# A change to a kernel

A Trainium2 kernel in raw Bass. Each change is traced through the code before it is run; then its result is given, and at the end why.

## The kernel

This version passes the check below.

~~~python
import concourse.bass as bass
from concourse import mybir
from contextlib import ExitStack
import numpy as np
class Signal:
    def __init__(self, handle, unit=1):
        self.handle, self.unit, self.value = handle, unit, 0
    def give(self):
        self.value += self.unit
        return self, self.value
class Queue:
    def __init__(self, signal):
        self.steps, self.signal = [], signal
    def do(self, make, *marks, signal=None, quiet=False):
        mark = None if quiet else (signal or self.signal).give()
        self.steps.append((make, marks, mark))
        return mark
    def emit(self, engine):
        reached = {}
        for make, marks, mark in self.steps:
            for sig, value in marks:
                if reached.get(sig.handle.name, 0) < value:
                    engine.wait_ge(sig.handle, value)
                    reached[sig.handle.name] = value
            instruction = make(engine)
            if mark is not None:
                instruction.then_inc(mark[0].handle, mark[0].unit)
def recurrent_gated_moe(nc: bass.Bass, x, w13t, w2t, router_wt, router_b, gate_wt, gate_b_row, state_wt, input_wt,
                        state_b, input_b, rec_at, out_wt, out_b_row, ln_w, ln_b, out):
    f32, f16, bf16, i32, u32 = (mybir.dt.float32, mybir.dt.float16, mybir.dt.bfloat16, mybir.dt.int32,
                                mybir.dt.uint32)
    ALU, ACT, AX = mybir.AluOpType, mybir.ActivationFunctionType, mybir.AxisListType
    P = 128
    T, D = x.shape
    KD = D // P
    NT = T // P
    E = router_wt.shape[2]
    NE = w13t.shape[1]
    N = rec_at.shape[0]
    F = w2t.shape[0]
    TOPK = 4
    ROUTE_SCALE = 2.5
    EPS = 1e-5
    BT = 4
    NB = NT // BT
    BW = BT * P
    G = P // N
    L = 16
    C = BW // L
    SEQS = 2
    XS, WS = 16.0, 64.0
    DESCALE = 1.0 / (XS * WS)
    ctx = ExitStack()
    with ctx:
        def sb(name, shape, dt=f32):
            return ctx.enter_context(nc.sbuf_tensor(name, shape, dt))
        def pb(name, shape, dt=f32):
            return ctx.enter_context(nc.psum_tensor(name, shape, dt))
        def sem(name, unit=1):
            return Signal(ctx.enter_context(nc.semaphore(name)), unit)
        x_sb = sb("x_sb", [P, NT, D])
        xn_f = sb("xn_f", [P, BT, D])
        mix_sb = sb("mix_sb", [P, NT, D])
        y_sb = sb("y_sb", [P, NT, D])
        xT = sb("xT", [P, 2, KD, T], f16)
        xn_parts = sb("xn_parts", [P, 2, BT, D], f16)
        zn_f = sb("zn_f", [P, BT, D])
        zn_parts = sb("zn_parts", [P, 2, BT, D], f16)
        zT = sb("zT", [P, 2, KD, BW], f16)
        stats = sb("stats", [P, NT, 6])
        mean_var = sb("mean_var", [P, NT, 2])
        var2 = sb("var2", [P, 2, NT])
        root2 = sb("root2", [P, 2, NT])
        newton = sb("newton", [P, 2, NT])
        rstd2 = sb("rstd2", [P, 2, NT])
        ident_f = sb("ident_f", [P, P])
        ident_h = sb("ident_h", [P, P], f16)
        shift_f = sb("shift_f", [P, P])
        ones_col = sb("ones_col", [P, 1])
        ones_row3 = sb("ones_row3", [3, P], bf16)
        lnw_sb = sb("lnw_sb", [P, KD])
        lnb_sb = sb("lnb_sb", [P, KD])
        router_f = sb("router_f", [P, KD, E])
        router_p = sb("router_p", [P, 2, KD, E], f16)
        router_bias = sb("router_bias", [P, E])
        gate_f = sb("gate_f", [P, KD, D])
        gate_p = sb("gate_p", [P, 2, KD, D], f16)
        state_f = sb("state_f", [P, 2, KD, N])
        state_sum = sb("state_sum", [P, KD, N])
        state_rep = sb("state_rep", [P, KD, G, N])
        state_w = sb("state_w", [P, KD, N])
        state_pad = sb("state_pad", [P, 2, KD, 2 * P - N], f16)
        sbias = sb("sbias", [P, 2])
        state_bias = sb("state_bias", [P, 1])
        rec_bd = sb("rec_bd", [P, P])
        outw_p = sb("outw_p", [P, 2, G, D], f16)
        bias_rows = sb("bias_rows", [3, 2, D], bf16)
        scores = sb("scores", [P, NT, E])
        iota_e = sb("iota_e", [P, E])
        comb = sb("comb", [P, NT, E])
        norm = sb("norm", [P, NT])
        w_stage = sb("w_stage", [P, 2, KD * 2 * F + D])
        w_part = sb("w_part", [P, 2, 2, KD * 2 * F + D], f16)
        silu_f = zn_f[:, :, :].rearrange("p (s b) d -> p s (b d)", s=2)
        h_f = zn_parts[:, :, :, :].bitcast(f32).rearrange("p s b d -> p s (b d)")
        h_p = xn_parts[:, :, :, :].rearrange("p s (i b) d -> p s i (b d)", i=2)
        u_sb = sb("u_sb", [P, C, L])
        H = [sb(f"H{i}", [P, C, L]) for i in range(2)]
        H_p = sb("H_p", [P, 2, C, L], f16)
        start = [sb(f"start{i}", [P, C]) for i in range(2)]
        differ = sb("differ", [P, C])
        differ_max = sb("differ_max", [P, 1])
        flag = sb("flag", [1, 1], i32)
        bank = [pb(f"bank{i}", [P, 512]) for i in range(8)]
        scratch, at = y_sb[:, :, :].rearrange("p n d -> p (n d)"), [0]
        def part_of_y(width, pattern=None, dt=f32, rows=P, **dims):
            v = scratch[0:rows, at[0]:at[0] + width]
            at[0] += width
            v = v if dt is f32 else v.bitcast(dt)
            return v.rearrange(pattern, **dims) if pattern else v
        bias_in = part_of_y(2 * D, "p (b d) -> p b d", rows=1, b=2)
        bias_f = part_of_y(2 * D, "p (b d) -> p b d", rows=1, b=2)
        bias_part = part_of_y(3 * D, "p (j b d) -> p j b d", dt=bf16, rows=1, j=3, b=2)
        outw_f = part_of_y(D)
        outw_c = part_of_y(D, "p (i d) -> p i d", dt=f16, i=2)
        biased = part_of_y(NT * E, "p (n e) -> p n e", e=E)
        top8 = part_of_y(NT * 8, "p (n e) -> p n e", e=8)
        idx8 = part_of_y(NT * 8, "p (n e) -> p n e", dt=u32, e=8)
        idx_f = part_of_y(NT * TOPK, "p (n e) -> p n e", e=TOPK)
        onehot = part_of_y(NT * E, "p (n e) -> p n e", e=E)
        s_pe, s_act, s_dve, s_pool = sem("pe_done"), sem("act_done"), sem("dve_done"), sem("pool_done")
        pe, act, dve, pool, sync = Queue(s_pe), Queue(s_act), Queue(s_dve), Queue(s_pool), Queue(None)
        def load(dst, src, name, *marks, queue=None):
            return (queue or sync).do(lambda e: e.dma_start(dst, src), *marks, signal=sem(name, 16))
        XL = 4
        x_view = x.rearrange("(n p) d -> p n d", p=P)
        x_in = [load(x_sb[:, n:n + XL, :], x_view[:, n:n + XL, :], f"x_in{n}") for n in range(0, NT, XL)]
        lnw_in = load(lnw_sb[:, :], ln_w, "lnw_in", queue=act)
        lnb_in = load(lnb_sb[:, :], ln_b, "lnb_in", queue=act)
        router_in = load(router_f[:, :, :], router_wt, "router_in", queue=act)
        gate_in = load(gate_f[:, :, :], gate_wt, "gate_in", queue=act)
        state_in = load(state_f[:, 0, :, :], state_wt, "state_in", queue=act)
        input_in = load(state_f[:, 1, :, :], input_wt, "input_in", queue=act)
        sb_in = load(sbias[:, 0:1], state_b, "sb_in", queue=act)
        ib_in = load(sbias[:, 1:2], input_b, "ib_in", queue=act)
        gb_in = load(bias_in[:, 0, :], gate_b_row, "gb_in", queue=act)
        ob_in = load(bias_in[:, 1, :], out_b_row, "ob_in", queue=act)
        rb_in = load(router_bias[:, :], router_b.broadcast_to([P, E]), "rb_in", queue=act)
        z = [pool.do(lambda e, t=t: e.memset(t, 0.0)) for t in
             (ident_f[:, :], ident_h[:, :], shift_f[:, :], rec_bd[:, :], outw_p[:, :, :, :], state_pad[:, :, :, :])]
        idf = pool.do(lambda e: e.affine_select(out=ident_f[:, :], in_=ident_f[:, :], compare_op=ALU.not_equal, fill=1.0,
                                                base=0, pattern=[[-1, P]], channel_multiplier=1), z[0])
        idh = pool.do(lambda e: e.affine_select(out=ident_h[:, :], in_=ident_h[:, :], compare_op=ALU.not_equal, fill=1.0,
                                                base=0, pattern=[[-1, P]], channel_multiplier=1), z[1])
        sh0 = pool.do(lambda e: e.affine_select(out=shift_f[:, :], in_=shift_f[:, :], compare_op=ALU.not_equal,
                                                fill=1.0, base=N, pattern=[[-1, P]], channel_multiplier=1), z[2])
        shift_ready = pool.do(lambda e: e.memset(shift_f[:, P // SEQS:P // SEQS + N], 0.0), sh0)
        ones_ready = [pool.do(lambda e: e.memset(ones_col[:, :], 1.0)), pool.do(lambda e: e.memset(ones_row3[:, :], 1.0))]
        iota_ready = pool.do(lambda e: e.iota(iota_e[:, :], pattern=[[1, E]], base=0, channel_multiplier=0,
                                              allow_small_or_imprecise_dtypes=True))
        s_bd, s_ow = sem("rec_in", 16), sem("outw_placed", 16)
        for g in range(G):
            rec_in = sync.do(lambda e, g=g: e.dma_start(rec_bd[g * N:(g + 1) * N, g * N:(g + 1) * N], rec_at), z[3],
                             signal=s_bd)
        outw_in = load(outw_f[:, :], out_wt, "outw_in", queue=act)
        WG = KD * 2 * F
        w_in, w_ready, w_used = {}, {}, {}
        def split_weights(e):
            free = w_used[e - 2] if e >= 2 else ()
            hi = act.do(lambda q: q.activation(w_part[:, e % 2, 0, :], w_stage[:, e % 2, :], ACT.Copy, scale=WS),
                        *w_in[e], *free)
            lo = dve.do(lambda q: q.scalar_tensor_tensor(out=w_part[:, e % 2, 1, :], in0=w_stage[:, e % 2, :], scalar=WS,
                                                         in1=w_part[:, e % 2, 0, :], op0=ALU.mult, op1=ALU.subtract), hi)
            w_ready[e] = (hi, lo)
        ORDER = [NE - 1] + list(range(NE - 1))
        r_hi = dve.do(lambda e: e.tensor_scalar(router_p[:, 0, :, :], router_f[:, :, :], WS, None, ALU.mult), router_in)
        r_lo = dve.do(lambda e: e.scalar_tensor_tensor(out=router_p[:, 1, :, :], in0=router_f[:, :, :], scalar=WS,
                                                       in1=router_p[:, 0, :, :], op0=ALU.mult, op1=ALU.subtract), r_hi)
        ssum = dve.do(lambda e: e.tensor_tensor(state_sum[:, :, :], state_f[:, 0, :, :], state_f[:, 1, :, :], ALU.add),
                      state_in, input_in)
        srep = dve.do(lambda e: e.tensor_copy(state_rep[:, :, :, :],
                                              state_sum[:, :, None, :].to_broadcast([P, KD, G, N])), ssum)
        MID = P - N
        for k in range(KD):
            sw = dve.do(lambda e, k=k: e.tensor_scalar(state_w[:, k, :], state_sum[:, k, :], lnw_sb[:, k:k + 1], WS,
                                                       ALU.mult, ALU.mult), ssum, lnw_in)
        sp_hi = dve.do(lambda e: e.tensor_copy(state_pad[:, 0, :, MID:P], state_w[:, :, :]), sw, z[5])
        sp_lo = dve.do(lambda e: e.tensor_tensor(state_pad[:, 1, :, MID:P], state_w[:, :, :], state_pad[:, 0, :, MID:P],
                                                 ALU.subtract), sp_hi)
        for k in range(KD):
            sb_mm = pe.do(lambda e, k=k: e.matmul(bank[7][:, 0:1], state_rep[:, k, :, :].rearrange("p g n -> p (g n)"),
                                                  lnb_sb[:, k:k + 1], start=k == 0, stop=k == KD - 1), srep, lnb_in)
        sb1 = dve.do(lambda e: e.tensor_tensor(state_bias[:, :], sbias[:, 0:1], sbias[:, 1:2], ALU.add), sb_in, ib_in)
        state_bias_ready = dve.do(lambda e: e.tensor_tensor(state_bias[:, :], state_bias[:, :], bank[7][:, 0:1], ALU.add),
                                  sb1, sb_mm)
        for k in range(KD):
            gb_mm = pe.do(lambda e, k=k: e.matmul(bank[6][0:1, 0:D], lnb_sb[:, k:k + 1], gate_f[:, k, :], start=k == 0,
                                                  stop=k == KD - 1), gate_in, lnb_in)
        b0 = dve.do(lambda e: e.tensor_tensor(bias_f[:, 0, :], bias_in[:, 0, :], bank[6][0:1, 0:D], ALU.add), gb_in, gb_mm)
        b1 = dve.do(lambda e: e.tensor_scalar(bias_f[:, 0, :], bias_f[:, 0, :], 1.0 / DESCALE, None, ALU.mult), b0)
        b2 = dve.do(lambda e: e.tensor_scalar(bias_f[:, 1, :], bias_in[:, 1, :], 1.0 / DESCALE, None, ALU.mult), ob_in)
        last = b2
        for j in range(3):
            last = dve.do(lambda e, j=j: e.tensor_copy(bias_part[:, j, :, :], bias_f[:, :, :]), b1, last)
            part = last
            if j < 2:
                last = dve.do(lambda e, j=j: e.tensor_tensor(bias_f[:, :, :], bias_f[:, :, :], bias_part[:, j, :, :],
                                                             ALU.subtract), last)
        s_br = sem("bias_rows_in", 16)
        for j in range(3):
            bias_ready = sync.do(lambda e, j=j: e.dma_start(bias_rows[j:j + 1, :, :], bias_part[:, j, :, :]), part,
                                 signal=s_br)
        for k in range(KD):
            gw = dve.do(lambda e, k=k: e.tensor_scalar(gate_f[:, k, :], gate_f[:, k, :], lnw_sb[:, k:k + 1], WS, ALU.mult,
                                                       ALU.mult), gb_mm, lnw_in)
        g_hi = dve.do(lambda e: e.tensor_copy(gate_p[:, 0, :, :], gate_f[:, :, :]), gw)
        g_lo = dve.do(lambda e: e.tensor_tensor(gate_p[:, 1, :, :], gate_f[:, :, :], gate_p[:, 0, :, :], ALU.subtract), g_hi)
        ow_hi = dve.do(lambda e: e.tensor_scalar(outw_c[:, 0, :], outw_f[:, :], WS, None, ALU.mult), outw_in)
        ow_lo = dve.do(lambda e: e.scalar_tensor_tensor(out=outw_c[:, 1, :], in0=outw_f[:, :], scalar=WS,
                                                        in1=outw_c[:, 0, :], op0=ALU.mult, op1=ALU.subtract), ow_hi)
        for g in range(G):
            outw_ready = sync.do(lambda e, g=g: e.dma_start(outw_p[g * N:(g + 1) * N, :, g, :],
                                                            outw_c[g * N:(g + 1) * N, :, :]), ow_lo, z[4], signal=s_ow)
        SB = NT // 4
        rstd_ready = []
        def norm_stats(q):
            r = slice(q * SB, (q + 1) * SB)
            for n in range(q * SB, (q + 1) * SB):
                st = dve.do(lambda e, n=n: e.bn_stats(stats[:, n, :], x_sb[:, n, :]), x_in[n // XL])
                mv = dve.do(lambda e, n=n: e.bn_aggr(mean_var[:, n, :], stats[:, n, :]), st)
            v = mean_var[:, r, 1]
            a = dve.do(lambda e: e.tensor_scalar(var2[:, 0, r], v, 1.0, EPS, ALU.mult, ALU.add), mv)
            b = dve.do(lambda e: e.tensor_scalar(var2[:, 1, r], v, 1.0 + EPS, EPS * EPS, ALU.mult, ALU.add), mv)
            s = act.do(lambda e: e.activation(root2[:, :, r], var2[:, :, r], ACT.Sqrt), a, b)
            y = dve.do(lambda e: e.reciprocal(rstd2[:, :, r], root2[:, :, r]), s)
            y = dve.do(lambda e: e.tensor_tensor(newton[:, :, r], rstd2[:, :, r], rstd2[:, :, r], ALU.mult), y)
            y = dve.do(lambda e: e.tensor_tensor(newton[:, :, r], newton[:, :, r], var2[:, :, r], ALU.mult), y)
            y = dve.do(lambda e: e.tensor_scalar(newton[:, :, r], newton[:, :, r], -0.5 * XS, 1.5 * XS, ALU.mult, ALU.add), y)
            rstd_ready.append(dve.do(lambda e: e.tensor_tensor(rstd2[:, :, r], rstd2[:, :, r], newton[:, :, r], ALU.mult), y))
        TP = [bank[0], bank[1]]
        ROUTE, U = bank[2], bank[3]
        GATE = [bank[4], bank[5]]
        bank_free = {0: None, 1: None}
        parts_free, zf_free, zT_free = (), (), {}
        xT_ready, gate_ready, tp = {}, {}, 0
        gate_bank_free = {0: (b0,), 1: ()}
        sqrt_last = None
        for q in range(4):
            norm_stats(q)
        for b in range(NB):
            ready = rstd_ready[b * BT // SB]
            for n in range(b * BT, (b + 1) * BT):
                nx = dve.do(lambda e, n=n, i=n % BT: e.tensor_scalar(xn_f[:, i, :], x_sb[:, n, :], mean_var[:, n, 0:1],
                                                           rstd2[:, 0, n:n + 1], ALU.subtract, ALU.mult),
                            ready, *zf_free)
            for n in range(b * BT, (b + 1) * BT):
                nz = dve.do(lambda e, n=n, i=n % BT: e.tensor_scalar(zn_f[:, i, :], x_sb[:, n, :], mean_var[:, n, 0:1],
                                                                     rstd2[:, 1, n:n + 1], ALU.subtract, ALU.mult),
                            ready, *zf_free)
            xh = act.do(lambda e: e.activation(xn_parts[:, 0, :, :], xn_f[:, :, :], ACT.Copy), nx, *parts_free)
            xl = pool.do(lambda e: e.tensor_tensor(xn_parts[:, 1, :, :], xn_f[:, :, :], xn_parts[:, 0, :, :],
                                                   ALU.subtract), xh)
            zh = act.do(lambda e: e.activation(zn_parts[:, 0, :, :], zn_f[:, :, :], ACT.Copy), nz)
            zl = pool.do(lambda e: e.tensor_tensor(zn_parts[:, 1, :, :], zn_f[:, :, :], zn_parts[:, 0, :, :],
                                                   ALU.subtract), zh)
            zf_free = (zl,)
            made = []
            for src, dst, hi, lo, cols in ((xn_parts, xT, xh, xl, b * BW), (zn_parts, zT, zh, zl, 0)):
                for part in range(2):
                    tb = TP[tp % 2].bitcast(f16) if False else TP[tp % 2][:, :].bitcast(f16)
                    free = bank_free[tp % 2]
                    for k in range(KD):
                        for i in range(BT):
                            t = pe.do(lambda e, k=k, i=i, part=part, tb=tb, src=src:
                                      e.transpose(tb[:, (k * BT + i) * P:(k * BT + i + 1) * P],
                                                  src[:, part, i, k * P:(k + 1) * P], ident_h[:, :]),
                                      idh, lo if part else hi, *((free,) if free else ()))
                    extra = zT_free.get(b - 1, ()) if src is zn_parts else ()
                    eng = act if part == 0 else dve
                    view = tb.rearrange("p (k t) -> p k t", k=KD)
                    d = dst[:, part, :, cols:cols + BW]
                    if eng is act:
                        ev = act.do(lambda e, d=d, view=view: e.activation(d, view, ACT.Copy), t, *extra)
                    else:
                        ev = dve.do(lambda e, d=d, view=view: e.tensor_copy(d, view), t, *extra)
                    bank_free[tp % 2] = ev
                    made.append(ev)
                    tp += 1
            parts_free = (t,)
            xT_ready[b] = made[0:2]
            for i in range(BT):
                n = b * BT + i
                for j, (pa, pw, k) in enumerate([(pa, pw, k) for k in range(KD) for pa in range(2) for pw in range(2)]):
                    rt = pe.do(lambda e, n=n, j=j, pa=pa, pw=pw, k=k:
                               e.matmul(ROUTE[:, n * E:(n + 1) * E], xT[:, pa, k, n * P:(n + 1) * P],
                                        router_p[:, pw, k, :], start=j == 0, stop=j == 2 * 2 * KD - 1), *made[0:2], r_lo)
            for k in range(KD):
                for j, (pz, pw) in enumerate(((0, 0), (0, 1), (1, 0))):
                    um = pe.do(lambda e, b=b, k=k, j=j, pz=pz, pw=pw:
                               e.matmul(U[:, :], state_pad[:, pw, k, MID - b * N:MID - b * N + P], zT[:, pz, k, :],
                                        start=b == 0 and k == 0 and j == 0, stop=b == NB - 1 and k == KD - 1 and j == 2),
                               *made[2:4], sp_lo)
            for i in range(BT):
                n = b * BT + i
                gbk = GATE[n % 2]
                for k in range(KD):
                    for pz, pw in ((0, 0), (0, 1), (1, 0)):
                        pe.do(lambda e, i=i, k=k, pz=pz, pw=pw, gbk=gbk:
                              e.matmul(gbk[:, 0:D], zT[:, pz, k, i * P:(i + 1) * P], gate_p[:, pw, k, :],
                                       start=k == 0 and pz == 0 and pw == 0, stop=False),
                              g_lo, *gate_bank_free[n % 2], quiet=True)
                gm = pe.do(lambda e, gbk=gbk: e.matmul(gbk[:, 0:D], ones_row3[:, :], bias_rows[:, 0, :], start=False,
                                                       stop=True), bias_ready, ones_ready[1])
                gs = act.do(lambda e, n=n, gbk=gbk: e.activation(mix_sb[:, n, :], gbk[:, 0:D], ACT.Sigmoid,
                                                                 scale=DESCALE), gm)
                gate_bank_free[n % 2] = (gs,)
                gate_ready[n] = gs
            zT_free[b] = (gm,)
        u_ready = act.do(lambda e: e.activation(u_sb[:, :, :].rearrange("p c j -> p (c j)"), U[:, :], ACT.Identity,
                                                bias=state_bias[:, 0:1], scale=DESCALE), um, state_bias_ready)
        sc = act.do(lambda e: e.activation(scores[:, :, :].rearrange("p n e -> p (n e)"), ROUTE[:, :], ACT.Sigmoid,
                                           scale=DESCALE), rt)
        bi = dve.do(lambda e: e.tensor_tensor(biased[:, :, :], scores[:, :, :],
                                              router_bias[:, None, :].to_broadcast([P, NT, E]), ALU.add), sc, rb_in)
        for n in range(NT):
            mx = dve.do(lambda e, n=n: e.max(top8[:, n, :], biased[:, n, :]), bi)
            ix = dve.do(lambda e, n=n: e.max_index(idx8[:, n, :], top8[:, n, :], biased[:, n, :]), mx)
        xf = dve.do(lambda e: e.tensor_copy(idx_f[:, :, :], idx8[:, :, 0:TOPK]), ix)
        m = xf
        for k in range(TOPK):
            dst = comb[:, :, :] if k == 0 else onehot[:, :, :]
            m = dve.do(lambda e, k=k, dst=dst: e.tensor_tensor(dst, idx_f[:, :, k:k + 1].to_broadcast([P, NT, E]),
                                                               iota_e[:, None, :].to_broadcast([P, NT, E]),
                                                               ALU.is_equal), m, iota_ready)
            if k:
                m = dve.do(lambda e: e.tensor_tensor(comb[:, :, :], comb[:, :, :], onehot[:, :, :], ALU.add), m)
        m = dve.do(lambda e: e.tensor_tensor(comb[:, :, :], comb[:, :, :], scores[:, :, :], ALU.mult), m)
        m = dve.do(lambda e: e.tensor_reduce(norm[:, :], comb[:, :, :], AX.X, ALU.add), m)
        m = dve.do(lambda e: e.reciprocal(norm[:, :], norm[:, :]), m)
        m = dve.do(lambda e: e.tensor_tensor(comb[:, :, :], comb[:, :, :],
                                             norm[:, :, None].to_broadcast([P, NT, E]), ALU.mult), m)
        comb_ready = dve.do(lambda e: e.tensor_scalar(comb[:, :, :], comb[:, :, :], ROUTE_SCALE / WS, None, ALU.mult), m)
        SP = [bank[6], bank[7]]
        scan_free = {0: (b0,), 1: (state_bias_ready,)}
        scan = {"tanh": None, "n": 0, "start": None}
        def scan_step(p, j):
            n = scan["n"]
            sp, first = SP[n % 2], p == 0 and j == 0
            a = pe.do(lambda e: e.matmul(sp[:, 0:C], ident_f[:, :], u_sb[:, :, j], start=True, stop=first), idf, u_ready,
                      *scan_free[n % 2])
            if not first:
                h = H[p][:, :, j - 1] if j else start[p - 1][:, :]
                a = pe.do(lambda e: e.matmul(sp[:, 0:C], rec_bd[:, :], h, start=False, stop=True), rec_in,
                          scan["tanh"] if j else scan["start"])
            t = act.do(lambda e: e.activation(H[p][:, :, j], sp[:, 0:C], ACT.Tanh), a)
            scan["tanh"] = t
            scan_free[n % 2] = (t,)
            scan["n"] += 1
        def scan_shift(p):
            n = scan["n"]
            sp = SP[n % 2]
            m = pe.do(lambda e: e.matmul(sp[:, 0:1], shift_f[:, :], H[p][:, C - 1:C, L - 1], start=True, stop=True),
                      shift_ready, scan["tanh"], *scan_free[n % 2])
            a = dve.do(lambda e: e.tensor_copy(start[p][:, 1:C], H[p][:, 0:C - 1, L - 1]), scan["tanh"])
            b = dve.do(lambda e: e.tensor_copy(start[p][:, 0:1], sp[:, 0:1]), m)
            scan_free[n % 2] = (b,)
            scan["n"] += 1
            scan["start"] = b
        def scan_check():
            n = scan["n"]
            sp = SP[n % 2]
            d = dve.do(lambda e: e.tensor_tensor(differ[:, :], start[0][:, :], start[1][:, :], ALU.not_equal), scan["start"])
            d = dve.do(lambda e: e.tensor_reduce(differ_max[:, :], differ[:, :], AX.X, ALU.add), d)
            m = pe.do(lambda e: e.matmul(sp[0:1, 0:1], differ_max[:, :], ones_col[:, :], start=True, stop=True), d,
                      ones_ready[0], *scan_free[n % 2])
            return dve.do(lambda e: e.tensor_copy(flag[:, :], sp[0:1, 0:1]), m)
        scan_work = ([lambda j=j: scan_step(0, j) for j in range(L)] + [lambda: scan_shift(0)]
                     + [lambda j=j: scan_step(1, j) for j in range(L)] + [lambda: scan_shift(1), scan_check])
        GB, UB, YB = [bank[0], bank[1]], [bank[2], bank[3]], [bank[4], bank[5]]
        gu_free = {0: (bank_free[0],) + (bank_free[1],) + (sc,), 1: (bank_free[0], bank_free[1], u_ready)}
        y_free = {0: gate_bank_free[0], 1: gate_bank_free[1]}
        ymark = {}
        h_free, hl_free = {0: (), 1: ()}, {0: (), 1: ()}
        pending = None
        units = [(oe, b) for oe in range(NE) for b in range(NB)]
        def down(unit, n, h_ready):
            oe, b = unit
            e_idx = ORDER[oe]
            s = n % 2
            for half in range(BT // 2):
                yb = YB[half % 2]
                for i2 in range(2):
                    i = half * 2 + i2
                    for j, (ph, pw) in enumerate(((0, 0), (0, 1), (1, 0))):
                        ym = pe.do(lambda e, i=i, i2=i2, j=j, ph=ph, pw=pw, yb=yb:
                                   e.matmul(yb[:, i2 * D:(i2 + 1) * D], h_p[:, s, ph, i * P:(i + 1) * P],
                                            w_part[:, oe % 2, pw, WG:WG + D], start=j == 0, stop=j == 2),
                                   *h_ready, *y_free[half % 2])
                last = None
                for i2 in range(2):
                    t = b * BT + half * 2 + i2
                    yp = yb[:, i2 * D:(i2 + 1) * D]
                    if oe == 0:
                        last = dve.do(lambda e, t=t, yp=yp: e.tensor_scalar(y_sb[:, t, :], yp, 1.0 / WS, None, ALU.mult), ym)
                    else:
                        last = dve.do(lambda e, t=t, yp=yp, c=e_idx: e.scalar_tensor_tensor(
                            out=y_sb[:, t, :], in0=yp, scalar=comb[:, t, c:c + 1], in1=y_sb[:, t, :], op0=ALU.mult,
                            op1=ALU.add), ym, comb_ready, ymark[t])
                    ymark[t] = last
                y_free[half % 2] = (last,)
            h_free[s] = (ym,)
            if b == NB - 1:
                w_used[oe] = (ym,)
        def load_w(oe):
            marks = w_ready[oe - 2] if oe >= 2 else ()
            e = ORDER[oe]
            w_in[oe] = (load(w_stage[:, oe % 2, 0:WG], w13t[:, e, :], f"w13_in{oe}x", *marks),
                        load(w_stage[:, oe % 2, WG:WG + D], w2t[:, e, :], f"w2_in{oe}x", *marks))
        load_w(0)
        split_weights(0)
        for n, (oe, b) in enumerate(units):
            if b == 1 and oe + 1 < NE:
                load_w(oe + 1)
            if b == 3 and oe + 1 < NE:
                split_weights(oe + 1)
            s = n % 2
            for half, bk in ((0, GB[s]), (1, UB[s])):
                first = True
                for k in range(KD):
                    for px, pw in ((0, 0), (0, 1), (1, 0)):
                        m = pe.do(lambda e, half=half, bk=bk, k=k, px=px, pw=pw, oe=oe, b=b, first=first:
                                  e.matmul(bk[:, :], w_part[:, oe % 2, pw, (2 * k + half) * F:(2 * k + half + 1) * F],
                                           xT[:, px, k, b * BW:(b + 1) * BW], start=first,
                                           stop=k == KD - 1 and (px, pw) == (1, 0)),
                                  *w_ready[oe], *xT_ready[b], *gu_free[s])
                        first = False
                if half == 0:
                    sg = act.do(lambda e, bk=bk, s=s: e.activation(silu_f[:, s, :], bk[:, :], ACT.Silu, scale=DESCALE), m,
                                *hl_free[s])
            hf = dve.do(lambda e, bk=bk, s=s: e.scalar_tensor_tensor(out=h_f[:, s, :], in0=bk[:, :], scalar=DESCALE,
                                                                     in1=silu_f[:, s, :], op0=ALU.mult, op1=ALU.mult),
                        m, sg)
            gu_free[s] = (hf,)
            hh = act.do(lambda e, s=s: e.activation(h_p[:, s, 0, :], h_f[:, s, :], ACT.Copy), hf, *h_free[s])
            hl = pool.do(lambda e, s=s: e.tensor_tensor(h_p[:, s, 1, :], h_f[:, s, :], h_p[:, s, 0, :], ALU.subtract), hh)
            hl_free[s] = (hl,)
            if pending:
                down(*pending)
            pending = ((oe, b), n, (hh, hl))
            if scan_work:
                last = scan_work.pop(0)()
                if not scan_work:
                    flag_ready = last
        down(*pending)
        fb = {k: ctx.enter_context(nc.semaphore(f"fb_{k}")) for k in ("sum", "state", "next", "copied")}
        def differs(eng):
            eng.wait_ge(flag_ready[0].handle, flag_ready[1])
            return eng.value_load(flag[0:1, 0:1], min_val=0, max_val=P * C)
        def take(eng, s):
            eng.wait_ge(s, 1)
            eng.sem_inc(s, -1)
        PASSES = T // SEQS // L - 1
        def fallback_pe(eng):
            v = differs(eng)
            with eng.If(v != 0):
                with eng.Fori(0, PASSES):
                    for j in range(L):
                        eng.matmul(SP[0][:, 0:C], ident_f[:, :], u_sb[:, :, j], start=True, stop=False)
                        h = H[1][:, :, j - 1] if j else start[1][:, :]
                        eng.matmul(SP[0][:, 0:C], rec_bd[:, :], h, start=False, stop=True).then_inc(fb["sum"], 1)
                        take(eng, fb["state"])
                    eng.matmul(SP[1][:, 0:1], shift_f[:, :], H[1][:, C - 1:C, L - 1], start=True, stop=True)\
                        .then_inc(fb["next"], 1)
                    take(eng, fb["copied"])
        def fallback_act(eng):
            v = differs(eng)
            with eng.If(v != 0):
                with eng.Fori(0, PASSES):
                    for j in range(L):
                        take(eng, fb["sum"])
                        eng.activation(H[1][:, :, j], SP[0][:, 0:C], ACT.Tanh).then_inc(fb["state"], 1)
        def fallback_dve(eng):
            v = differs(eng)
            with eng.If(v != 0):
                with eng.Fori(0, PASSES):
                    take(eng, fb["next"])
                    eng.tensor_copy(start[1][:, 1:C], H[1][:, 0:C - 1, L - 1])
                    eng.tensor_copy(start[1][:, 0:1], SP[1][:, 0:1]).then_inc(fb["copied"], 1)
        block = ctx.enter_context(nc.Block())
        pe2, act2, dve2, pool2, sync2 = (Queue(s_pe), Queue(s_act), Queue(s_dve), Queue(s_pool), Queue(None))
        hh = act2.do(lambda e: e.activation(H_p[:, 0, :, :], H[1][:, :, :], ACT.Copy, scale=XS), flag_ready)
        hl = dve2.do(lambda e: e.scalar_tensor_tensor(out=H_p[:, 1, :, :], in0=H[1][:, :, :], scalar=XS,
                                                      in1=H_p[:, 0, :, :], op0=ALU.mult, op1=ALU.subtract), hh)
        Hv = [H_p[:, i, :, :].rearrange("p c j -> p (c j)") for i in range(2)]
        fin_free = {0: y_free[0], 1: y_free[1]}
        s_out = sem("out_stored", 16)
        OB = [bank[4], bank[5]]
        for n in range(NT):
            ob, g, i = OB[n % 2], n // BT, n % BT
            for j, (ph, pw) in enumerate(((0, 0), (0, 1), (1, 0))):
                pe2.do(lambda e, j=j, ph=ph, pw=pw, ob=ob, g=g, i=i:
                       e.matmul(ob[:, 0:D], Hv[ph][:, i * P:(i + 1) * P], outw_p[:, pw, g, :], start=j == 0, stop=False),
                       hh, hl, outw_ready, *fin_free[n % 2], quiet=True)
            om = pe2.do(lambda e, ob=ob: e.matmul(ob[:, 0:D], ones_row3[:, :], bias_rows[:, 1, :], start=False, stop=True),
                        bias_ready)
            sg = act2.do(lambda e, n=n: e.activation(y_sb[:, n, :], y_sb[:, n, :], ACT.Silu), ymark[n])
            a = dve2.do(lambda e, n=n, ob=ob: e.scalar_tensor_tensor(out=mix_sb[:, n, :], in0=ob[:, 0:D], scalar=DESCALE,
                                                                     in1=mix_sb[:, n, :], op0=ALU.mult, op1=ALU.mult),
                        om, gate_ready[n])
            fin_free[n % 2] = (a,)
            r = dve2.do(lambda e, n=n: e.tensor_scalar(xn_f[:, n % BT, :], x_sb[:, n, :], mean_var[:, n, 0:1],
                                                       rstd2[:, 0, n:n + 1], ALU.subtract, ALU.mult))
            a = dve2.do(lambda e, n=n: e.scalar_tensor_tensor(out=mix_sb[:, n, :], in0=xn_f[:, n % BT, :], scalar=1.0 / XS,
                                                              in1=mix_sb[:, n, :], op0=ALU.mult, op1=ALU.add), a, r)
            a = pool2.do(lambda e, n=n: e.tensor_tensor(mix_sb[:, n, :], mix_sb[:, n, :], y_sb[:, n, :], ALU.mult), a, sg)
            a = pool2.do(lambda e, n=n: e.tensor_tensor(y_sb[:, n, :], mix_sb[:, n, :], x_sb[:, n, :], ALU.add), a)
            o_view = out.rearrange("(n p) d -> p n d", p=P)
            done = sync2.do(lambda e, n=n: e.dma_start(o_view[:, n, :], y_sb[:, n, :]), a, signal=s_out)
        sync2.do(lambda e: e.wait_ge(done[0].handle, done[1]), quiet=True)
        @block.tensor
        def _(eng):
            pe.emit(eng)
            fallback_pe(eng)
            pe2.emit(eng)
        @block.scalar
        def _(eng):
            act.emit(eng)
            fallback_act(eng)
            act2.emit(eng)
        @block.vector
        def _(eng):
            dve.emit(eng)
            fallback_dve(eng)
            dve2.emit(eng)
        @block.gpsimd
        def _(eng):
            pool.emit(eng)
            pool2.emit(eng)
        @block.sync
        def _(eng):
            sync.emit(eng)
            sync2.emit(eng)
def kernel(**inputs):
    import concourse.bacc as bacc
    from concourse.bass_utils import run_bass_kernel_spmd
    a = {k: np.asarray(v) for k, v in inputs.items()}
    P = 128
    B, S, D = a["L0_attn_x"].shape
    def on_partitions(w):
        return w.reshape(w.shape[0], D // P, P).transpose(2, 1, 0)
    w13 = np.concatenate([a["L0_ffn_w13"], a["L0_ffn_w13_s"][None]])
    w2 = np.concatenate([a["L0_ffn_w2"], a["L0_ffn_w2_s"][None]])
    n_e, gu, _ = w13.shape
    n = a["L0_attn_A"].shape[0]
    arrays = {
        "x": a["L0_attn_x"].reshape(B * S, D),
        "w13t": w13.reshape(n_e, gu, D // P, P).transpose(3, 0, 2, 1).reshape(P, n_e, (D // P) * gu),
        "w2t": w2.transpose(2, 0, 1),
        "router_wt": on_partitions(a["L0_ffn_gate_w"]),
        "router_b": a["L0_ffn_gate_b"][None],
        "gate_wt": on_partitions(a["L0_attn_Wg"]),
        "gate_b_row": a["L0_attn_bg"][None],
        "state_wt": on_partitions(a["L0_attn_Ws"]),
        "input_wt": on_partitions(a["L0_attn_Wi"]),
        "state_b": np.tile(a["L0_attn_bs"], P // n)[:, None],
        "input_b": np.tile(a["L0_attn_bi"], P // n)[:, None],
        "rec_at": a["L0_attn_A"].T,
        "out_wt": np.tile(a["L0_attn_Wo"].T, (P // n, 1)),
        "out_b_row": a["L0_attn_bo"][None],
        "ln_w": a["L0_attn_ln_w"].reshape(D // P, P).T,
        "ln_b": a["L0_attn_ln_b"].reshape(D // P, P).T,
    }
    arrays = {f"in_{k}": np.ascontiguousarray(v) for k, v in arrays.items()}
    nc = bacc.Bacc("TRN2", target_bir_lowering=False, num_devices=1)
    args = [nc.dram_tensor(k, v.shape, mybir.dt.from_np(v.dtype), kind="ExternalInput").ap() for k, v in arrays.items()]
    out = nc.dram_tensor("out", (B * S, D), mybir.dt.float32, kind="ExternalOutput").ap()
    recurrent_gated_moe(nc, *args, out)
    r = run_bass_kernel_spmd(nc, [arrays], core_ids=[0])
    return r.results[0]["out"].reshape(B, S, D)
~~~

## The check

Each version is built for the chip and then run in the instruction-level simulator with its race detector on. The run must end, and the outputs must be finite and agree with the reference within bounds. A version can fail by a data race, a semaphore race, a deadlock, NaN or inf, wrong values, a read of memory that it has not written, or a refusal by the build. The simulator fills memory that was never written with NaN and refuses most reads of bytes that still belong to an earlier tile.

## Change 1, to the kernel above

~~~diff
--- before.py
+++ after.py
@@ -462,7 +462,8 @@
         PASSES = T // SEQS // L - 1
         def fallback_pe(eng):
             v = differs(eng)
-            with eng.If(v != 0):
+            take(eng, fb["copied"])
+            with eng.If(v == 0):
                 with eng.Fori(0, PASSES):
                     for j in range(L):
                         eng.matmul(SP[0][:, 0:C], ident_f[:, :], u_sb[:, :, j], start=True, stop=False)
@@ -474,14 +475,16 @@
                     take(eng, fb["copied"])
         def fallback_act(eng):
             v = differs(eng)
-            with eng.If(v != 0):
+            with eng.If(v == 0):
                 with eng.Fori(0, PASSES):
                     for j in range(L):
                         take(eng, fb["sum"])
                         eng.activation(H[1][:, :, j], SP[0][:, 0:C], ACT.Tanh).then_inc(fb["state"], 1)
         def fallback_dve(eng):
             v = differs(eng)
-            with eng.If(v != 0):
+            eng.memset(start[1][:, :], 0.0)
+            eng.memset(H[1][:, :, :], 0.0).then_inc(fb["copied"], 1)
+            with eng.If(v == 0):
                 with eng.Fori(0, PASSES):
                     take(eng, fb["next"])
                     eng.tensor_copy(start[1][:, 1:C], H[1][:, 0:C - 1, L - 1])
~~~

### Trace

1. The hunks, in diff order.
 - `fallback_pe`: adds `take(eng, fb["copied"])` after `differs`, outside the If, and turns the condition into `v == 0`. Touches semaphore `fb_copied` and the later reads of `start[1]`, `H[1]`, banks 6 and 7.
 - `fallback_act`: only the condition turns. Writes `H[1][:, :, j]`, reads bank 6.
 - `fallback_dve`: memset of `start[1]` [128, C], memset of `H[1]` [128, C, 16] with `then_inc(fb["copied"], 1)`, then the turned condition.

2. Sizes. BW = 512, L = 16, C = 32. The offset `MID - b * N` fills 128 rows of U, so NB = G. T is not printed; PASSES = T // SEQS // L - 1. Start columns: 32 groups per batch block, shifted between blocks by `shift_f`, zeroed at the sequence boundary by the memset of the N columns from `P // SEQS`.

3. Can the memsets hit live readers? DVE first waits for `flag_ready`. That comes after the check matmul, after `not_equal` on `start[1]`, after `scan["start"]`, whose copy waited for the shift matmul reading `H[1]`. All scan readers of `H[1]` and `start[1]` are behind it, and so is the last tanh. Both outputs are fp32 SBUF, legal for VectorE.

4. Is the unsignalled `start[1]` memset complete when PE reads it? PE takes `copied`, raised by the following `H[1]` memset. The Trainium skill's VectorE page says the engine's queue is strict FIFO, and that a next op starts only once the pipe empties unless it is not held. It also warns that this gap is no visibility fence for a dependent neighbour. Here a whole 512-element memset stands between, and the reader waits for its completion. The order rests on in-order completion on one engine.

5. Semaphore `copied` by hand: DVE 0→1, PE waits ≥1, -1→0. Pass 1: PE runs j = 0..15, raises `next`; DVE takes it, copies twice, raises `copied` 0→1; PE takes it to 0. Could two raises stack? The second needs `next`, which PE gives only after its first take. The last pass ends at 0.

6. `sum` and `state`: PE raises `sum` to 1, ACT waits and subtracts, tanh raises `state`, PE subtracts, next j. ACT's subtraction precedes its tanh in program order, and PE's next raise waits for that tanh. No stacking at j = 0, 7 or 15.

7. Banks. Scan slots number 16+1+16+1 = 34, so the check uses SP[0], read by DVE before the flag. First fallback matmul on bank 6 follows. Tanh reads bank 6 and PE waits before overwriting. Bank 7 is read by DVE between `next` and `copied`. The down and output matmuls use banks 4 and 5.

8. Values when v is 0. `start[0]` equals `start[1]` bit for bit, so 16 steps wash out any start the scan saw. From zeros, pass 1 reproduces the `H[0]` recurrence, its shift gives `start[0]`, pass 2 reproduces the old `H[1]`, and later passes repeat it. Only PASSES passes from zero leave the last chunk of each sequence without full history, but the fixed point is reached at pass 2. Result identical.

9. Values when v is not 0: `H[1]` stays zero and is stored in `H_p`: wrong, and the DVE memset would be unordered with ACT's `hh`. Does v equal 0? Matrix values are not printed. The two-pass scan is built for that case, but it cannot be proven here.

10. After the block, `hh` on ACT reads `H[1]` waiting only for `flag_ready`. The last tanh wrote column 15 on the same engine just before, with no wait between. The skill warns that same-engine read-after-write can be stale on VectorE, and for a ScalarE accumulator output used as scale. This is a true weak point newly executed. `hh` starts with a 512-element stream, and ScalarE is strict FIFO; whether the detector flags this pair is not shown. DVE's `hl` waits for `hh`, behind the tanh in ACT order. This stays open as the main risk.

11. `v == 0` uses the same expression type as `v != 0`; all three engines branch alike, so no engine is left waiting.

12. Weighing: handshakes balance, and with a zero flag the forced recomputation lands on the same states. A nonzero flag would give wrong values; the adjacent ACT pair could give a race. The riskiest new access is PE's read of `start[1]`, closed by `take(eng, fb["copied"])`. The forecast is a pass, with those two doubts remaining.

Verdict before the run: it passes the check (chance of passing: 62 in 100).

### Result

The version failed with a data race.

~~~text
RaceCondition: Single-core race (core 0)
READ(H1) without proper synchronization with prior op WRITE(H1) which is Activation instruction #2435, but this READ is only synchronized with Activation instructions through #2434.
Prior Instruction I-6098 : ACT Activation out=[dt.float32@H1_set+15:[[512, 128], [16, 32]]] in=[dt.float32@bank6_set:[[512, 128], [1, 32]], 0, 1, 0] func=ActivationFunctionType.Tanh  update:S[fb_state]++1
Current Instruction I-6104 : ACT Activation wait:S[dve_done]>=457 out=[dt.float16@H_p_set:[[1024, 128], [1, 512]]] in=[dt.float32@H1_set:[[512, 128], [1, 512]], 0, 16, 0] func=ActivationFunctionType.Copy  update:S[act_done]++1
~~~

## Trying a fix

Step 10 found it: Activation #2435 (I-6098) is the last tanh, writing `H1_set+15`; I-6104 is `hh`, waiting only for `dve_done` 457 and ordered through #2434. ACT needs a completion that follows that tanh; DVE's first copy, behind `next`, can give one each pass.

~~~diff
--- before.py
+++ after.py
@@ -453,5 +453,5 @@
                     flag_ready = last
         down(*pending)
-        fb = {k: ctx.enter_context(nc.semaphore(f"fb_{k}")) for k in ("sum", "state", "next", "copied")}
+        fb = {k: ctx.enter_context(nc.semaphore(f"fb_{k}")) for k in ("sum", "state", "next", "copied", "seen")}
         def differs(eng):
             eng.wait_ge(flag_ready[0].handle, flag_ready[1])
@@ -481,4 +481,5 @@
                         take(eng, fb["sum"])
                         eng.activation(H[1][:, :, j], SP[0][:, 0:C], ACT.Tanh).then_inc(fb["state"], 1)
+                    take(eng, fb["seen"])
         def fallback_dve(eng):
             v = differs(eng)
@@ -488,5 +489,5 @@
                 with eng.Fori(0, PASSES):
                     take(eng, fb["next"])
-                    eng.tensor_copy(start[1][:, 1:C], H[1][:, 0:C - 1, L - 1])
+                    eng.tensor_copy(start[1][:, 1:C], H[1][:, 0:C - 1, L - 1]).then_inc(fb["seen"], 1)
                     eng.tensor_copy(start[1][:, 0:1], SP[1][:, 0:1]).then_inc(fb["copied"], 1)
         block = ctx.enter_context(nc.Block())
~~~

The chain tanh, `state`, PE, `next`, DVE copy, `seen`, ACT now puts every tanh before `hh`. Per pass `seen` goes 0, 1, 0; DVE cannot raise it again before ACT has taken it and run the next pass. One semaphore is added, with no new wait cycle. The branch was taken, so the flag was zero here and the states should repeat. A later fault behind the first remains possible, but none is visible in the code. Chance of passing: 88 in 100.

The patched version passed the check.

The pass confirms that `seen` balances and that its chain orders the last tanh before `hh`; the patched version was not run on a chip. The patch cures the fault and gives up only the overlap of `hh` with the shift matmul and DVE's first copy of the last pass. The forecast's "none is visible in the code" is false: with a nonzero flag, `H[1]` stays zero and `hh` is unordered with DVE's memset, as step 9 said, and `take(eng, fb["seen"])` sits inside the If, so it does not help there (not run). That place needs mending too.

## Why change 1 failed

The rule, as the message states it, is that a read needs synchronization with the write even on one engine; queue order is not enough. Before the change, the zero flag skipped this branch, where the same pair already stood behind `v != 0`.

Step 10 already cites the warning about a same-engine read-after-write. For this data the last pass rewrites the bytes of the pass before, so stale bytes would be the same; likely only the checker objects.

The trace in hindsight. Step 10 found the exact pair, then leaned on "ScalarE is strict FIFO" and left it open, and step 12 forecast a pass. Strict FIFO orders starts, not visibility. The kernel's own habit showed the need: dependent steps on one queue carry marks, as in `dve.do(..., m)` throughout the routing code. Following the last `state` would have shown that PE alone takes it and passes nothing back to ACT.

Step 10 also cleared `hl` by "behind the tanh in ACT order", and the result holds: DVE itself takes `next`, which PE raises only after it has taken the last tanh's `state`, so `hl` was ordered after that tanh before the patch as well. Step 8 holds in its result: equal starts reproduce the states from pass 2 on. Step 12 called PE's read of `start[1]` the riskiest new access, although step 10 had named the pair that failed as the main risk. Step 4 credits strict FIFO to the VectorE page; the skill's TensorE and PSUM pages state it.

Step 9's second fault remains in the patched version. `take(eng, fb["seen"])` sits inside the If, so a nonzero flag still leaves `H[1]` zeroed and `hh` unordered with the memset (not run).

To carry over. When a change makes a dormant branch run, follow the last write of its loop to the first read after the branch, even on the same engine, and ask which wait proves that last write complete. An older mark and FIFO order do not.
